# A change to a kernel

A Trainium2 kernel in raw Bass. Each change is traced through the code before it is run; then its result is given, and at the end why.

## The inputs

From the reference program:

~~~python
kernel_name = 'mk_gps_d2_gnn_r16_5f9f5f'
~~~

The reference program's inputs, by name, type and shape:

~~~text
x: float32 [6250, 256]
src: int32 [100000]
dst: int32 [100000]
L0_gnn_W: float32 [256, 256]
L0_mix_W_qkv: float32 [256, 384]
L0_mix_W_out: float32 [128, 256]
L0_mix_b_out: float32 [256]
L0_ffn_gate_w: float32 [256, 16]
L0_ffn_gate_b: float32 [16]
L0_ffn_w1: float32 [16, 256, 512]
L0_ffn_b1: float32 [16, 512]
L0_ffn_w2: float32 [16, 512, 256]
L0_ffn_b2: float32 [16, 256]
L0_ffn_gamma: float32 [256]
L0_ffn_beta: float32 [256]
L1_gnn_W: float32 [256, 512]
L1_gnn_b: float32 [256]
L1_mix_Wq: float32 [256, 256]
L1_mix_bq: float32 [256]
L1_mix_Wk: float32 [256, 256]
L1_mix_bk: float32 [256]
L1_mix_Wv: float32 [256, 256]
L1_mix_bv: float32 [256]
L1_mix_Wo: float32 [256, 256]
L1_mix_bo: float32 [256]
L1_mix_W1: float32 [256, 1024]
L1_mix_b1: float32 [1024]
L1_mix_W2: float32 [1024, 256]
L1_mix_b2: float32 [256]
L1_mix_ln1_g: float32 [256]
L1_mix_ln1_b: float32 [256]
L1_mix_ln2_g: float32 [256]
L1_mix_ln2_b: float32 [256]
L1_ffn_attention_mask: float32 [8, 1, 1, 256]
L1_ffn_wr: float32 [256, 1]
L1_ffn_br: float32 [1]
L1_ffn_w1: float32 [256, 1024]
L1_ffn_b1: float32 [1024]
L1_ffn_w2: float32 [1024, 256]
L1_ffn_b2: float32 [256]
~~~

## The kernel

This version passes the check below. Parts that the changes do not touch are left out, as marked.

~~~python
from contextlib import ExitStack
import concourse.bass as bass
from concourse import mybir
ALU = mybir.AluOpType
ACT = mybir.ActivationFunctionType
AX_X = mybir.AxisListType.X
F32 = mybir.dt.float32
F32R = mybir.dt.float32r
BF16 = mybir.dt.bfloat16
I32 = mybir.dt.int32
U32 = mybir.dt.uint32
RMAX = bass.bass_isa.ReduceOp.max
ds = bass.ds
P = 128
D = 256
# ... lines 16 to 26 left out
KVW = 257
# ... lines 28 to 43 left out
def after(eng, sem, n):
    if isinstance(n, int) and n <= 0:
        return
    eng.wait_ge(sem, n)
# ... lines 48 to 93 left out
def cycled(eng, step, n, of, peel=None):
# ... lines 95 to 102 left out
class Scope:
# ... lines 104 to 114 left out
    def banks(self, name, n, *shape):
        return [self.bank(f"{name}{i}", *shape) for i in range(n)]
# ... lines 117 to 165 left out
class Kernel:
# ... lines 167 to 178 left out
    def build(self, stages=99):
        nc = self.nc
        with ExitStack() as ctx:
# ... lines 182 to 184 left out
            self.XT = s.sb("XT", [P, KB, ROWS])
            self.ident = s.sb("ident", [P, P])
            self.ones = s.sb("ones", [P, P])
            self.before = s.sb("before", [P, P])
# ... lines 189 to 238 left out
    def layer0_front(self):
        nc = self.nc
        with ExitStack() as ctx:
            s = self.scope(ctx, "l0")
            self.M = s.sb("M", [P, KB, D])
            self.W0 = s.sb("W0", [P, KB, 2 * D])
# ... lines 245 to 254 left out
    def front_stage(self):
        nc, io = self.nc, self.io
        X, XT = self.X, self.XT
# ... lines 258 to 264 left out
        S = NX - 2 * NE
# ... lines 266 to 272 left out
        with ExitStack() as ctx:
# ... lines 274 to 306 left out
            turned = s.banks("turned", 2, KB, P)
            h_ps = s.banks("h_ps", NH, 2, D)
# ... lines 309 to 315 left out
            with nc.Block() as block:
                @block.sync
                def _(sp):
# ... lines 319 to 321 left out
                    sp.dma_start(self.ident[:, :], io["ident"]).then_inc(consts_in, 16)
# ... lines 323 to 325 left out
                    sp.dma_start(self.W0[:, :, :], io["l0_w"].rearrange("(b p) n -> p b n", p=P)).then_inc(w_in, 16)
# ... lines 327 to 362 left out
                def _(pool):
# ... lines 364 to 367 left out
                    nc.gpsimd.tensor_copy(spread_low[:, LOW:2 * LOW], self.ident[0:LOW, 0:LOW]).then_inc(spread_ready, 1)
# ... lines 369 to 385 left out
                def _(act):
# ... lines 387 to 390 left out
                    def copy_xt(t, p):
                        after(act, turned_ready, t + 1)
                        nc.scalar.copy(XT[:, :, ds(t * P, P)], turned[p][:, :, :]).then_inc(xt_kept, 1)
# ... lines 394 to 519 left out
                def _(pe):
# ... lines 521 to 527 left out
                    def turn(t, p):
                        after(pe, xn_ready, t + 1)
                        after(pe, xt_kept, t - 1)
                        for b in range(KB):
                            last = nc.tensor.transpose(turned[p][:, b, :], xn[p][:, b * P:(b + 1) * P], self.ident[:, :])
                        last.then_inc(turned_ready, 1)
                    def project(t):
# ... lines 535 to 543 left out
                        for c in range(KB):
                            last = nc.tensor.matmul(h_ps[i % NH][:, t % 2, :], XT[:, c, t * P:(t + 1) * P], self.W0[:, c, 0:D],
# ... lines 546 to 574 left out
                        for k in range(2):
                            project(2 * (NE + i + 1) + k)
                    turn(T - 1, 0)
                    for t in range(2 * (NE + AHEAD // 2 + 1), T):
                        project(t)
    def gather_stage(self):
        nc, io = self.nc, self.io
        X = self.X
        NB = 8
        NG = 4
        NH = 8
        NA = 4
        NS = 4
        NP = 2
        LAG = 4
        PT = 2 * GE
        PAIRS = G // 2
        with ExitStack() as ctx:
            s = self.scope(ctx, "gcn")
            msg = [self.XN[:, i * GE * D:(i + 1) * GE * D].rearrange("p (c d) -> p c d", d=D) for i in range(NB)]
            hot = [s.sb(f"hot{i}", [P, GE, P]) for i in range(NH // 2)]
            lo_hot = [s.sb(f"lo_hot{i}", [P, P, PT], BF16) for i in range(NS // 2)]
            hi_eq = [s.sb(f"hi_eq{i}", [P, T, PT], BF16) for i in range(2)]
            hi_hot = [s.sb(f"hi_hot{i}", [P, T, PT], BF16) for i in range(NS // 2)]
            seen_sb = [s.sb(f"seen_sb{i}", [P, PT * T], I32) for i in range(2)]
            tile_no = [s.sb(f"tile_no{i}", [P, PT * T]) for i in range(2)]
            last_seen = s.sb("last_seen", [P, PT * T])
            last_tile = s.sb("last_tile", [P, PT * T])
            bits = lo_hot[0][:, :, :].rearrange("p n c -> p (n c)").bitcast(I32)[:, 0:PT * T]
            steps = s.sb("steps", [P, 2])
            rest = self.XN[:, NB * GE * D:]
            two_of = lambda i: rest[:, 2 * G * i:2 * G * (i + 1)].rearrange("p (k g) -> p k g", k=2)
            one_of = lambda i: rest[:, G * i:G * (i + 1)]
            scale, tile_f, mask, reach_f = [two_of(i) for i in range(4)]
            taken = 2 * G
            for i in range(NH // 2):
                hot.append(rest[:, taken:taken + GE * P].rearrange("p (c n) -> p c n", n=P))
                taken += GE * P
            for i in range(NS // 2):
                lo_hot.append(rest[:, taken:taken + P * PT // 2].bitcast(BF16).rearrange("p (n c) -> p n c", c=PT))
                taken += P * PT // 2
                hi_hot.append(rest[:, taken:taken + T * PT // 2].bitcast(BF16).rearrange("p (n c) -> p n c", c=PT))
                taken += T * PT // 2
            keys = rest[:, taken:taken + P]
            values = rest[:, taken + P:taken + 2 * P + 1]
            qc = rest[:, taken:taken + D]
            xt = [piece.rearrange("p (b n) -> p b n", b=KB) for piece in (rest[:, taken + 2 * P + 1:taken + 2 * P + 1 + D], s.sb("xt1", [P, D])[:, :])]
            taken += 2 * P + 1 + D
            assert NB * GE * D + taken <= T * KVW
            CW = 512
            NC = -(-N_NODES // CW)
            SLOTS = (0, 1, 2, 4, 5, 6)
            NK = len(SLOTS)
            KQ = (T - 1) // NK
            CHUNKED = 2
            ATT = CHUNKED + KQ
            PLAIN = ATT + KQ
            assert KQ * NK == T - 1 and NK % 2 == 0 and PLAIN < G // NB and NC + 2 < CHUNKED * NB
            wk = lambda b: self.W0[:, b, D:D + P]
            wq_t = self.W0[:, 0, 0:D]
            w_out = self.W0[:, 1, 0:D]
            b_out = self.W0[0:1, 0, D:2 * D]
            less_max = s.sb("less_max", [1, P])
            chunk_max = s.sb("chunk_max", [P, NC])
            key_max = s.sb("key_max", [P, 1])
            k_sum = s.sb("k_sum", [P, 1])
            k_inv = s.sb("k_inv", [P, 1])
            tile_i = two_of(4).bitcast(I32)
            of_tile = two_of(5)[0:T, :, :]
            least, width, narrow = [one_of(i) for i in (12, 13, 14)]
            last_one, moved = [one_of(i) for i in (12, 13)]
            least_i = one_of(15).bitcast(I32)
            dinv_t = rest[0:T, 16 * G:16 * G + P]
            spare = [h[0:1, :, :].rearrange("p c n -> p (c n)") for h in hot[1:4]]
            row_of = lambda i: spare[i // 2][:, G * (i % 2):G * (i % 2 + 1)]
            wide, tiles, pairs, upto = [row_of(i) for i in range(4)]
            rank, zero_row = [rest[0:1, 16 * G + P + G * i:16 * G + P + G * (i + 1)] for i in range(2)]
            column = s.sb("column", [1, G], I32)
            wide_tab = s.sb("wide_tab", [1, G, 4], I32)
            n_wide = s.sb("n_wide", [1, 1], I32)
# ... lines 655 to 661 stand in the diff
            ctx_ps = tab_bank[:, 0:P + 1]
            side = s.bank("side")
            sides = [side, tab_bank]
            tile_no_in = s.sem("tile_no_in")
            w_in = s.sem("w_in")
            b_in = s.sem("b_in")
            chunk_done = s.sem("chunk_done")
            chunk_taken = s.sem("chunk_taken")
            max_turned = s.sem("max_turned")
            max_ready = s.sem("max_ready")
            ones_ready = s.sem("ones_ready")
            xt_ready = s.sem("xt_ready")
            kv_done = s.sem("kv_done")
            kv_taken = s.sem("kv_taken")
            ctx_ready = s.sem("ctx_ready")
            ctx_chain = s.sem("ctx_chain")
            qc_done = s.sem("qc_done")
            m_done = s.sem("m_done")
            add_done = s.sem("add_done")
            attended = s.sem("attended")
            chain = s.sem("chain")
            turned = s.sem("turned")
            dinv_t_ready = s.sem("dinv_t_ready")
            tab_done = s.sem("tab_done")
            msg_in = s.sems("msg_in", NB)
            hot_ready = s.sem("hot_ready")
            src_hot = s.sem("src_hot")
            hi_ready = s.sem("hi_ready")
            summed = s.sem("summed")
            added = s.sem("added")
            seen_ready = s.sem("seen_ready")
            seen_copied = s.sem("seen_copied")
            step_ready = s.sem("step_ready")
            tile_no_ready = s.sem("tile_no_ready")
            lasts_kept = s.sem("lasts_kept")
            wide_idx_ready = s.sem("wide_idx_ready")
            wide_in = s.sem("wide_in")
            wide_base = s.sem("wide_base")
            wide_hot = s.sem("wide_hot")
            wide_summed = s.sem("wide_summed")
            wide_added = s.sem("wide_added")
            def wide_word(eng, g, k, low, high):
                return eng.value_load(wide_tab[0:1, ds(g, 1), k:k + 1].rearrange("a b c -> a (b c)"), min_val=low, max_val=high)
            def edge_tiles(g):
                return -(-N_EDGES // P) - GE * g if isinstance(g, int) and g == G - 1 else GE
            def wide_count(eng):
                return eng.value_load(n_wide[0:1, 0:1], min_val=0, max_val=G)
            def wide_groups(eng, body, n):
                with eng.If(n > 0):
                    with eng.Fori(0, G) as g:
                        first = wide_word(eng, g, 0, 0, T - 1)
                        end = wide_word(eng, g, 1, 0, T)
                        with eng.If(first < end):
                            off = wide_word(eng, g, 2, 0, (G + 1) * T)
                            no = wide_word(eng, g, 3, 0, G)
                            body(g, first, end, off, no)
                        eng.sem_inc(self.passed, 1)
                    eng.sem_inc(self.passed, 1)
            with nc.Block() as block:
                @block.sync
                def _(sp):
                    for i in range(2):
                        sp.dma_start(tile_no[0][:, i * GE * T:(i + 1) * GE * T], io["tile_no"][i]).then_inc(tile_no_in, 16)
                    sp.dma_start(wq_t, io["l0_wq_t"]).then_inc(w_in, 16)
                    sp.dma_start(w_out, io["l0_w_out"]).then_inc(w_in, 16)
                    sp.wait_ge(tile_no_in, 32)
                    sp.wait_ge(w_in, 32)
                    sp.wait_ge(ctx_ready, 1)
                    sp.dma_start(b_out, io["l0_vecs"][0:1, :]).then_inc(b_in, 16)
                    sp.wait_ge(b_in, 16)
                @block.scalar
                def _(act):
                    act.wait_ge(tile_no_in, 32)
                    act.wait_ge(step_ready, 2)
                    nc.scalar.activation(tile_no[1][:, :], tile_no[0][:, :], ACT.Identity, bias=steps[:, 0:1]).then_inc(tile_no_ready, 1)
                    def place(h, k):
                        after(act, src_hot, 2 * h + 2)
                        after(act, seen_ready, h - NS + 1)
                        nc.scalar.activation(hi_hot[k % NS][:, :, :], hi_eq[k % 2][:, :, :], ACT.Copy, scale=self.spot).then_inc(hi_ready, 1)
                    def keep_seen(h, k):
# ... lines 742 to 747 left out
                    def copy_xt(t, p):
                        nc.scalar.copy(xt[p][:, :, :], self.XT[:, :, ds(t * P, P)]).then_inc(xt_ready, 1)
# ... lines 750 to 815 left out
                def _(dve):
# ... lines 817 to 876 left out
                    def add_up(g, b, q, seen_so_far=0):
                        after(dve, summed, g + 1)
                        after(dve, added, 2 * g)
                        after(dve, attended, seen_so_far)
                        for k in range(2):
                            x = X[:, ds(cols[0] + k * D, D)]
                            nc.vector.scalar_tensor_tensor(x, acc[b % NA][:, :], scale[:, k, ds(g, 1)], x, ALU.mult, ALU.add).then_inc(added, 1)
# ... lines 884 to 895 left out
                    def add_attention(t, p, n, m):
                        after(dve, add_done, n)
                        after(dve, added, m)
                        x = X[:, ds(t * D, D)]
                        nc.vector.tensor_tensor(x, x, sides[p][:, 0:D], ALU.add).then_inc(attended, 1)
                    def turn(q, b, done=0):
                        late = (NB * q + b - LAG, (b - LAG) % NB, q + (b - LAG) // NB)
                        have = not isinstance(q, int) or late[0] >= 0
                        ahead = not isinstance(q, int) or NB * q + b < G
                        if have:
                            columns(*late)
                        if ahead:
                            sources(NB * q + b, b, q)
                            targets(NB * q + b, b, q)
                        if have:
                            add_up(*late, done)
                            last_edges(*late)
                    for g in range(CHUNKED * NB):
                        turn(g // NB, g % NB)
                        if 2 <= g < NC + 2:
                            chunk(g - 2)
                        if g == NC + 2:
                            dve.wait_ge(chunk_taken, NC)
                            nc.vector.tensor_reduce(key_max[:, :], chunk_max[:, :], AX_X, ALU.max).then_inc(max_ready, 1)
                    dve.wait_ge(max_turned, 1)
                    nc.vector.tensor_scalar(less_max[:, :], side[0:1, 0:P], -1.0, None, ALU.mult).then_inc(max_ready, 1)
                    with dve.Fori(CHUNKED, ATT) as q:
                        for b in range(NB):
                            turn(q, b)
                    dve.wait_ge(ctx_ready, 1)
                    nc.vector.tensor_copy(k_sum[:, :], ctx_ps[:, P:P + 1]).then_inc(ctx_chain, 1)
                    dve.wait_ge(ctx_chain, 1)
                    nc.vector.reciprocal(k_inv[:, :], k_sum[:, :]).then_inc(ctx_chain, 1)
                    dve.wait_ge(ctx_chain, 2)
                    nc.vector.tensor_scalar(keys[:, :], ctx_ps[:, 0:P], k_inv[:, 0:1], SCALE0, ALU.mult, ALU.mult).then_inc(ctx_chain, 1)
                    dve.wait_ge(ctx_chain, 3)
                    nc.vector.tensor_tensor(values[:, 0:P], keys[:, :], self.same_head[:, :], ALU.mult).then_inc(ctx_chain, 1)
                    dve.wait_ge(qc_done, 1)
                    nc.vector.tensor_copy(qc[:, :], side[:, 0:D]).then_inc(ctx_chain, 1)
                    dve.wait_ge(m_done, 1)
                    nc.vector.tensor_copy(self.M[:, :, :], side[:, :].rearrange("p (b d) -> p b d", d=D)).then_inc(ctx_chain, 1)
                    dve.sem_inc(attended, 1)
                    with dve.Fori(ATT, PLAIN) as q:
                        for b in range(NB):
                            t = NK * (q - ATT) + sum(x < b for x in SLOTS)
                            turn(q, b, t + 1)
                            if b in SLOTS:
                                add_attention(t, SLOTS.index(b) % 2, t + 2, 2 * (NB * q + b - LAG + 1))
                    add_attention(T - 1, 0, T + 1, 2 * (NB * PLAIN - LAG))
                    dve.wait_ge(attended, T + 1)
                    with dve.Fori(PLAIN, G // NB) as q:
                        for b in range(NB):
                            turn(q, b)
                    n_groups = wide_count(dve)
                    for g in range(G // NB * NB, G):
                        turn(g // NB, g % NB)
                    for g in range(G - LAG, G):
                        last_edges(g, g % NB, g // NB)
                    dve.wait_ge(lasts_kept, 2 * PAIRS)
                    link(nc.vector.tensor_scalar(bits[:, :], last_seen[:, :].bitcast(I32), 23, None, ALU.logical_shift_right))
                    link(nc.vector.scalar_tensor_tensor(last_seen[:, :], last_tile[:, :], 256.0, bits[:, :], ALU.mult, ALU.add))
                    nc.vector.tensor_reduce(self.last_edge[:, :], last_seen[:, :].rearrange("p (c t) -> p t c", c=PT), AX_X, ALU.max)
                    for g in range(G - LAG, G):
                        columns(g, g % NB, g // NB)
                        add_up(g, g % NB, g // NB)
                    dve.wait_ge(added, 2 * G)
                    def add_wide(g, first, end, off, no):
                        with dve.Fori(first, end) as j:
                            after(dve, wide_summed, j + off + 1)
                            nc.vector.tensor_scalar(iota_j[:, :], self.iota[:, :], tile_base[:, ds(j, 1)], None, ALU.add).then_inc(wide_base, 1)
                            after(dve, wide_base, j + off + 1)
                            nc.vector.tensor_tensor(hot[0][:, :, :], self.dstF[:, ds(GE * g, GE)].unsqueeze(2).broadcast_to([P, GE, P]),
                                                    iota_j[:, :].unsqueeze(1).broadcast_to([P, GE, P]), ALU.is_equal).then_inc(wide_hot, 1)
                            after(dve, wide_summed, j + off + 2)
                            nc.vector.scalar_tensor_tensor(X[:, ds(j * D, D)], acc[0][:, :], self.dinv[:, ds(j, 1)], X[:, ds(j * D, D)],
                                                           ALU.mult, ALU.add).then_inc(wide_added, 1)
                            after(dve, wide_added, j + off + 1)
                    for ready in (wide_base, wide_hot, wide_added):
                        dve.sem_inc(ready, T)
                    wide_groups(dve, add_wide, n_groups)
                @block.tensor
                def _(pe):
                    pe.sem_inc(wide_summed, T + 1)
                    nc.tensor.transpose(tab[0:T, 0, 0:P], self.dinv[:, :], self.ident[:, :]).then_inc(turned, 1)
                    pe.wait_ge(dinv_t_ready, 1)
                    nc.tensor.matmul(tab[:, :, :], dinv_t[:, :], of_tile[:, :, :], start=True, stop=True).then_inc(tab_done, 1)
                    def sum_up(g, b, q):
                        n = edge_tiles(g)
                        after(pe, msg_in[b], 16 * GE * q + 16 * n)
                        after(pe, hot_ready, g + 1)
                        after(pe, added, 2 * (g - NA + 1))
# ... lines 987 to 992 stand in the diff
                        for c in range(PT):
                            last = nc.tensor.matmul(seen[k % NP][:, c * T:(c + 1) * T], lo_hot[k % NS][:, :, c], hi_hot[k % NS][:, :, c], start=True, stop=True)
                        last.then_inc(seen_ready, 1)
                    def groups(q, n):
                        for b in range(n):
# ... lines 998 to 1003 stand in the diff
                        for b in range(KB):
                            last = nc.tensor.matmul(sides[c % 2][:, 0:w], wk(b), self.XT[:, b, c * CW:c * CW + w], start=(b == 0), stop=(b == KB - 1))
                        last.then_inc(chunk_done, 1)
                    def keys_and_values(n, p, rows):
                        after(pe, xt_ready, n)
                        after(pe, kv_taken, n - 1)
                        for b in range(KB):
                            nc.tensor.matmul(side[0:rows, 0:2 * P], xt[p][:, b, 0:rows], self.W0[:, b, D:2 * D], start=(b == 0), stop=False)
                        nc.tensor.matmul(side[0:rows, 0:P], self.ones[0:1, 0:rows], less_max[:, :], start=False, stop=True).then_inc(kv_done, 1)
                    def context(n, rows):
                        after(pe, kv_taken, n)
                        nc.tensor.matmul(ctx_ps[:, :], keys[0:rows, :], values[0:rows, :], start=isinstance(n, int), stop=False)
                    def attention(n, p):
                        after(pe, xt_ready, T + 1 + n)
                        after(pe, attended, n - 1)
                        for b in range(KB):
                            nc.tensor.matmul(sides[p][:, 0:D], xt[p][:, b, :], self.M[:, b, :], start=(b == 0), stop=False)
                        nc.tensor.matmul(sides[p][:, 0:D], self.ones[0:1, :], b_out, start=False, stop=True).then_inc(add_done, 1)
                    for g in range(CHUNKED * NB):
                        b, q = g % NB, g // NB
                        sum_up(g, b, q)
                        if b % 2 == 1:
                            see(g // 2, b // 2)
                        if g < NC:
                            key_chunk(g)
                    pe.wait_ge(max_ready, 1)
                    nc.tensor.matmul(side[0:1, 0:P], key_max[:, :], self.ident[:, :], start=True, stop=True).then_inc(max_turned, 1)
                    pe.wait_ge(max_ready, 2)
                    keys_and_values(1, 1, LAST)
                    context(1, LAST)
                    with pe.Fori(CHUNKED, ATT) as q:
                        for b in range(NB):
                            n = NK * (q - CHUNKED) + sum(x < b for x in SLOTS) + 2
                            if b in SLOTS:
                                keys_and_values(n, SLOTS.index(b) % 2, P)
                            sum_up(NB * q + b, b, q)
                            if b % 2 == 1:
# ... lines 1041 to 1046 stand in the diff
                    nc.tensor.matmul(side[:, 0:D], values[:, 0:P], wq_t, start=True, stop=True).then_inc(qc_done, 1)
                    pe.wait_ge(ctx_chain, 5)
                    for b in range(KB):
                        last = nc.tensor.matmul(side[:, b * D:(b + 1) * D], qc[:, b * P:(b + 1) * P], w_out, start=True, stop=True)
                    last.then_inc(m_done, 1)
                    pe.wait_ge(ctx_chain, 6)
                    pe.wait_ge(b_in, 16)
                    pe.sem_inc(add_done, 1)
                    attention(1, 0)
                    with pe.Fori(ATT, PLAIN) as q:
                        for b in range(NB):
                            sum_up(NB * q + b, b, q)
                            if b % 2 == 1:
                                see(NB // 2 * q + b // 2, b // 2)
# ... lines 1061 to 1066 stand in the diff
                    for h in range(G // NB * NB // 2, PAIRS):
                        see(h, h % NS)
                    for g in range(G // NB * NB, G):
                        sum_up(g, g % NB, g // NB)
                    def sum_wide(g, first, end, off, no):
                        after_alone(pe, self.passed, wide_in, 16 * GE * (no + 1))
                        with pe.Fori(first, end) as j:
                            after(pe, wide_hot, j + off + 1)
                            for c in range(GE):
                                last = nc.tensor.matmul(acc[0][:, :], hot[0][:, c, :], msg[0][:, c, :], start=(c == 0), stop=(c == GE - 1))
                            last.then_inc(wide_summed, 1)
                    pe.wait_ge(added, 2 * G)
                    wide_groups(pe, sum_wide, n_groups)
    def moe_stage(self):
        nc = self.nc
        with ExitStack() as ctx:
            s = self.scope(ctx, "moe")
            half = KB * F0 + FB0 * D
            places = [self.held[0][:, half * i:half * (i + 1)] for i in range(2)]
            self.w1 = [w[:, 0:KB * F0].rearrange("p (b n) -> p b n", b=KB) for w in places]
            self.w2 = [w[:, KB * F0:half].rearrange("p (f d) -> p f d", d=D) for w in places]
            self.b2 = [s.sb(f"b2{i}", [P, D]) for i in range(2)]
            self.b1 = s.sb("b1", [P, E * FB0])
            self.beta = s.sb("beta", [P, D])
            self.rank_of = s.sb("rank_of", [P, 2 * T])
            self.start_of = s.sb("start_of", [P, 2 * T])
            self.gap_e = s.sb("gap_e", [P, T])
            self.listed = s.sb("listed", [P, MAX_TILES + 2], I32)
            self.gate()
            nc.clear_and_free_semaphores(nc.allocated_since(self.early_sems))
            nc.all_engine_barrier()
            self.experts(s)
    def weights(self, eng, e, p):
        io = self.io
        eng.dma_start(self.w1[p][:, :, :], io["e_w1"][ds(e, 1)].rearrange("o (b p) n -> p (o b) n", p=P)).then_inc(self.w_in[p], 16)
        eng.dma_start(self.w2[p][:, :, :], io["e_w2"][ds(e, 1)].rearrange("o (b p) n -> p (o b) n", p=P)).then_inc(self.w_in[p], 16)
        eng.dma_start(self.b2[p][:, :], spread(io["e_b2"][ds(e, 1), :], P)).then_inc(self.w_in[p], 16)
    def busy(self, bank, count):
        ones = self.ones[:, :].bitcast(BF16)
        for _ in range(count):
            self.nc.tensor.matmul(bank[:, :].rearrange("p (k n) -> p k n", k=2), ones[:, 0:P], ones.unsqueeze(1).broadcast_to([P, 2, 2 * P]), start=True, stop=True)
    def gate(self):
        nc, io = self.nc, self.io
        X = self.X
        XN = self.XN
        CT = 7
        C = T // CT
        PC = 2 * CT
        HB = 4
        marks, tile_words = C * PC * P // 2, PC * MAX_TILES
        assert C * CT == T and marks + (HB - 1) * tile_words <= KB * ROWS and PC % 2 == 0
        with ExitStack() as ctx:
            s = self.scope(ctx, "gate")
            gate_w = s.sb("gate_w", [P, KB, E])
            gate_b = s.sb("gate_b", [P, E])
            iota = s.sb("iota", [P, P])
            early = s.sb("early", [P, E])
            st = self.held[1][:, KB * F1 + FB1 * D - 6 * T:KB * F1 + FB1 * D].rearrange("p (t k) -> p t k", k=6)
            mv = s.sb("mv", [P, T, 2])
            sd = s.sb("sd", [P, T])
            rs = s.sb("rs", [P, T])
            shift = s.sb("shift", [P, T])
            xxt = [s.sb(f"xxt{i}", [P, KB, P]) for i in range(2)]
            logits = s.sb("logits", [P, CT, E])
            less = s.sb("less", [P, CT, E])
            marked = s.sb("marked", [P, CT, E])
            number = s.sb("number", [P, CT])
            top_v = s.sb("top_v", [P, 2, T])
            gap = s.sb("gap", [P, T])
            pick = s.sb("pick", [P, C, 2, CT, E], BF16)
            taken = s.sb("taken", [P, C + 1, CT + 1, E], BF16)
            ones = s.sb("ones", [P, P], BF16)
            before = s.sb("before", [P, P], BF16)
            own_rank = s.sb("own_rank", [P, 2, CT, E])
            whole = s.sb("whole", [P, PC], I32)
            lane_i = s.sb("lane_i", [P, PC], I32)
            window_i = s.sb("window_i", [P, PC], I32)
            lane = s.sb("lane", [P, C, PC])
            window = s.sb("window", [P, C, PC])
            iota_b = s.sb("iota_b", [P, P], BF16)
            iota_2 = s.sb("iota_2", [P, MAX_TILES, 2], BF16)
            flat = self.XT[:, :, :].rearrange("p b n -> p (b n)")
# ... lines 1149 to 1166 left out
            turned = s.banks("turned", 2, KB, P)
            logit_ps = s.banks("logit_ps", 2, CT, E)
            rank_ps = s.banks("rank_ps", 2, CT, E)
# ... lines 1170 to 1182 left out
            with nc.Block() as block:
# ... lines 1184 to 1428 left out
                def _(pe):
                    def turn(t):
                        pe.wait_ge(xn_ready, t + 1)
                        after(pe, xxt_ready, t - 1)
                        for b in range(KB):
                            last = nc.tensor.transpose(turned[t % 2][:, b, :], XN[:, KVW * t + P * b:KVW * t + P * b + P], self.ident[:, :])
# ... lines 1435 to 1476 left out
    def experts(self, s):
# ... lines 1478 to 1480 left out
        if True:
# ... lines 1482 to 1499 left out
            hid_ps = s.banks("hid_ps", 2, FB0 // 2, P)
# ... lines 1501 to 1520 left out
            with nc.Block() as block:
# ... lines 1522 to 1665 left out
                def _(pe):
                    def turn(i):
                        after(pe, xs_ready, i + 1)
                        after(pe, xst_ready, i)
                        for b in range(KB):
                            last = nc.tensor.transpose(turned[:, b, :], xs[:, b * P:(b + 1) * P], self.ident[:, :])
# ... lines 1672 to 1709 left out
    def combine_stage(self):
        nc, io = self.nc, self.io
        X, XT = self.X, self.XT
        XN = self.XN
        with ExitStack() as ctx:
# ... lines 1715 to 1730 left out
            q_phi = XT[:, :, :].rearrange("p b n -> p (b n)")
# ... lines 1732 to 1735 left out
            turned = s.banks("turned", 2, KB, P)
            kq_ps = s.banks("kq_ps", 2, 2 * D)
# ... lines 1738 to 1742 left out
            acc = s.banks("acc", KB, KVW)
# ... lines 1744 to 1776 left out
            with nc.Block() as block:
# ... lines 1778 to 1847 left out
                def _(dve):
# ... lines 1849 to 1903 left out
                    for b in range(KB):
                        nc.vector.tensor_copy(sums[:, b, :], acc[b][:, 0:D]).then_inc(sums_kept, 1)
                        nc.vector.tensor_copy(k_sums[:, b:b + 1], acc[b][:, D:KVW]).then_inc(k_sums_ready, 1)
# ... lines 1907 to 1922 left out
                def _(pe):
# ... lines 1924 to 1926 left out
                    for b in range(KB):
                        last = nc.tensor.transpose(z_ps[:, b * P:(b + 1) * P], bq[:, b:b + 1].broadcast_to([P, P]), self.ident[:, :])
                    last.then_inc(q_row_done, 1)
                    def turn(t, p, h):
                        after(pe, xn_ready, t + 1)
                        after(pe, xt_ready, t - 1)
                        for b in range(KB):
                            last = nc.tensor.transpose(turned[p][:, b, :], xn[p][:, b * P:(b + 1) * P], self.ident[:, :])
                        last.then_inc(turned_ready, 1)
                    def sum_kv(t, p, h):
# ... lines 1937 to 1940 left out
                        for b in range(KB):
                            last = nc.tensor.matmul(acc[b][:, :], k_phi[p][0:rows, b * P:(b + 1) * P], XN[0:rows, ds(t * KVW, KVW)], start=first, stop=stop)
# ... lines 1943 to 1960 left out
                    for q in range(KB):
                        for b in range(KB):
                            last = nc.tensor.transpose(turned[q][:, b, :], sums[:, b, q * P:(q + 1) * P], self.ident[:, :])
# ... lines 1964 to 1966 left out
                    for b in range(KB):
                        last = nc.tensor.transpose(u_ps[:, b * P:(b + 1) * P], k_sums[:, b:b + 1].broadcast_to([P, P]), self.ident[:, :])
# ... lines 1969 to 1979 left out
    def attend_stage(self):
        nc, io = self.nc, self.io
        X, XT = self.X, self.XT
        XN = self.XN
        NH = D // HEAD
        with ExitStack() as ctx:
# ... lines 1986 to 1988 left out
            q_phi = XT[:, :, :].rearrange("p b n -> p (b n)")
# ... lines 1990 to 2016 left out
            hid_ps = s.banks("hid_ps", 2, FB1 // 2, P)
# ... lines 2018 to 2031 left out
            with nc.Block() as block:
# ... lines 2033 to 2175 left out
                def _(pe):
                    def turn_o(t, p, h):
                        after(pe, o_ready, t + 1)
                        after(pe, ot_ready, t)
                        for b in range(KB):
                            last = nc.tensor.transpose(o_ps[:, b, :], o[:, b * P:(b + 1) * P], self.ident[:, :])
                        last.then_inc(o_turned, 1)
                    def turn_xp(t, p, h):
                        after(pe, xp_ready, t + 1)
                        after(pe, xpt_ready, t)
                        for b in range(KB):
                            last = nc.tensor.transpose(xp_ps[:, b, :], xp[p][:, b * P:(b + 1) * P], self.ident[:, :])
# ... lines 2188 to 2217 left out
    def select_stage(self):
        nc, io = self.nc, self.io
        with ExitStack() as ctx:
# ... lines 2221 to 2259 left out
            lane_hot = self.XT[:, 0, 0:TP * P // 2].bitcast(BF16).rearrange("p (c n u) -> p c n u", n=P, u=2)
# ... lines 2261 to 2266 left out
            NB = 4
# ... lines 2268 to 2278 left out
            turned = s.banks("turned", 2, KB, P)
            hid_ps = s.banks("hid_ps", 2, FB1 // 2, P)
            f_ps = s.banks("f_ps", 2, D)
# ... lines 2282 to 2286 left out
            added = s.sems("added", NB)
            with nc.Block() as block:
# ... lines 2289 to 2297 left out
                def _(pool):
# ... lines 2299 to 2306 left out
                    def put(t):
                        rows = min(P, KEEP - t * P)
                        pool.wait_ge(yw_ready, t + 1)
                        nc.gpsimd.indirect_dma_start(self.out, bass.IndirectOffsetOnAxis(node[0:rows, t:t + 1], 0), yw[t % NB][0:rows, :], None,
                                                     compute_op=ALU.add).then_inc(added[t % NB], 16)
# ... lines 2312 to 2316 left out
                    for b in range(NB):
                        pool.wait_ge(added[b], 16 * ((KT - b + NB - 1) // NB))
# ... lines 2319 to 2339 left out
                def _(dve):
# ... lines 2341 to 2417 left out
                    def scale(t, b, q):
                        after(dve, y_ready, t + 1)
                        after(dve, w_ready, t + 1)
                        after(dve, added[b], 16 * q)
# ... lines 2422 to 2424 left out
                def _(pe):
# ... lines 2426 to 2445 left out
                    def front(t, b, q):
# ... lines 2447 to 2449 left out
                        for c in range(KB):
                            last = nc.tensor.transpose(turned[p][:, c, :], xs[b][:, c * P:(c + 1) * P], self.ident[:, :])
# ... lines 2452 to 2469 left out
def _layout(inputs):
# ... lines 2471 to 2511 left out
    a["ident"] = np.eye(P, dtype=np.float32)
# ... lines 2513 to 2544 left out
~~~

## The check

Each version is built for the chip and then run in the instruction-level simulator with its race detector on. The run must end, and the outputs must be finite and agree with the reference within bounds. A version can fail by a data race, a semaphore race, a deadlock, NaN or inf, wrong values, a read of memory that it has not written, or a refusal by the build. The simulator fills memory that was never written with NaN and refuses most reads of bytes that still belong to an earlier tile.

## Change 1, to the kernel above

~~~diff
--- before.py
+++ after.py
@@ -655,7 +655,8 @@
             tile_base = s.sb("tile_base", [P, T])
             iota_j = hot[1][:, 0, :]
             wide_idx = s.sb("wide_idx", [P, GE], I32)
-            acc = s.banks("acc", NA, D)
+            acc_bank = s.banks("acc", NA, 2, D)
+            acc = [x[:, 0, :] for x in acc_bank]
             seen = s.banks("seen", NP, PT * T)
             tab_bank = s.bank("tab")
             tab = tab_bank[:, 0:2 * G].rearrange("p (k g) -> p k g", k=2)
@@ -987,6 +988,9 @@
                         for c in range(n):
                             last = nc.tensor.matmul(acc[b % NA][:, :], hot[b % NH][:, c, :], msg[b][:, c, :], start=(c == 0), stop=(c == n - 1))
                         last.then_inc(summed, 1)
+                    def stay_busy(b):
+                        for _ in range(3):
+                            nc.tensor.matmul(acc_bank[b % NA][:, 1, :], self.ident[:, :], self.W0[:, 0, 0:D], start=True, stop=True)
                     def see(h, k):
                         after(pe, hi_ready, h + 1)
                         after(pe, lasts_kept, 2 * (h - NP + 1))
@@ -998,6 +1002,7 @@
                             sum_up(NB * q + b, b, q)
                             if b % 2 == 1:
                                 see(NB // 2 * q + b // 2, b // 2)
+                            stay_busy(b)
                     def key_chunk(c):
                         w = min(CW, N_NODES - c * CW)
                         after(pe, chunk_taken, c - 1)
@@ -1041,6 +1046,7 @@
                                 see(NB // 2 * q + b // 2, b // 2)
                             if b in SLOTS:
                                 context(n, P)
+                            stay_busy(b)
                     nc.tensor.matmul(ctx_ps[:, :], self.M[0:1, 0, 0:P], self.M[0:1, 0, 0:P + 1], start=False, stop=True).then_inc(ctx_ready, 1)
                     pe.wait_ge(w_in, 32)
                     pe.wait_ge(ctx_chain, 4)
@@ -1061,6 +1067,7 @@
                             if b in SLOTS:
                                 j = SLOTS.index(b)
                                 attention(NK * (q - ATT) + j + 2, (j + 1) % 2)
+                            stay_busy(b)
                     with pe.Fori(PLAIN, G // NB) as q:
                         groups(q, NB)
                     n_groups = wide_count(pe)
~~~

### Trace

1. Diff hunks in order.
 - `acc_bank = s.banks("acc", NA, 2, D)`, with `acc` redefined as half 0 of each of four banks.
 - New `stay_busy(b)`: three matmuls into half 1 of `acc_bank[b % NA]`, reading `self.ident` and `self.W0[:, 0, 0:D]`. It increments and waits on nothing.
 - Calls at the end of each trip in `groups` (PLAIN loop), in the `Fori(CHUNKED, ATT)` loop and in the `Fori(ATT, PLAIN)` loop.

2. Does the space fit? A bank tile is now 2 x 256 x 4 = 2048 bytes, exactly one bank. The printed banks are acc 4, seen 2, tab 1 and side 1, which is 8. No bank is added. `acc[b % NA][:, :]` is still a [P, 256] view at offset 0, so `sum_up`, `add_up`, `sum_wide` and `add_wide` keep their shapes.

3. Are the new operands legal? The stationary operand is `ident` [128,128] in SBUF, the moving one [128,256] in SBUF, and the output is 256 fp32 columns at byte 1024 of one bank. K, M and N agree, and both inputs are the default-typed tiles that the passing matmuls also take. Legal.

4. Does `start=True` on half 1 damage half 0? The Trainium skill says that a first matmul clears the status bits of the whole bank but not the data. `sum_up(g)` has closed its chain with `stop=(c == n - 1)` before `stay_busy(b)` is issued, and the next chain in that bank, g+4, opens with `start=(c == 0)`. Matmuls keep program order. No partial sum is open, so the values survive. Other open chains live elsewhere: the context chain is in `tab_bank`.

5. Who writes `self.W0[:, 0, 0:D]` during this stage? `wq_t = self.W0[:, 0, 0:D]` is exactly the same range. The sync block issues `sp.dma_start(wq_t, io["l0_wq_t"]).then_inc(w_in, 16)`, and `w_out` goes to `W0[:, 1, 0:D]`. So the moving operand of `stay_busy` is the destination of a DMA in flight in this Block.

6. Which wait orders the tensor engine after that DMA? The printed one is `pe.wait_ge(w_in, 32)`, and it stands after the `Fori(CHUNKED, ATT)` loop and after the `ctx_ready` matmul. First trip: q = 2, b = 0, g = 16. The engine has waited for `dinv_t_ready`, `msg_in`, `hot_ready`, `added`, `hi_ready`, `lasts_kept`, `chunk_taken`, `max_ready`, `xt_ready` and `kv_taken`, then issues `stay_busy(0)`. None of those is `w_in`.

7. Can an indirect chain close it? The scalar block starts with `act.wait_ge(tile_no_in, 32)`, which counts the two `tile_no` DMAs, not `wq_t`. Both are issued by `sp` ahead of `wq_t`, and the Trainium skill states that DMAs from one queue do not complete in order, and only the full semaphore count shows that data has landed. In any case `tile_no` is the earlier one, so its completion says nothing of the later `wq_t`. `sp` itself waits for `w_in` and then `ctx_ready`; its next signal is `b_in`, which the PE awaits only after the loop. On the printed lines, no signal derived from `w_in` reaches the PE by q = 2. Some Pool, DVE and ACT lines are left out, but the printed PE code places its own `w_in` wait directly before the first legitimate use of `wq_t`. The read in the first loop and the DMA write are unordered: a data race, first met at g = 16.

8. Middle trips, q from ATT: `w_in` is already awaited, so the W0 read is ordered there. The row-0 DMA to `b_out` covers columns D to 2D and does not overlap.

9. Is the bank itself safe? `last.then_inc(summed, 1)` fires before `stay_busy`. DVE then does `after(dve, summed, g + 1)` and reads half 0 of the same bank while the three matmuls may write half 1. In the ATT loop `add_attention` waits `add_done` for attention issued about at g+1, before `add_up(g)` runs in turn g+4, which orders them. In the PLAIN loop no such wait is printed: DVE needs only `summed >= g + 1`. The lag of four makes overlap in time unlikely, yet orders nothing. The Trainium skill calls for guarding PSUM by bank and quadrant, not by address, so disjoint columns do not save it.

10. Deadlock? `stay_busy` changes no count and waits for nothing, so every total holds.

11. Weighing: two unordered pairs. The W0 read against the `wq_t` DMA comes first and lacks a wait on every schedule; the PE write against the DVE read of one bank comes second. In time the DMA has probably landed by g = 16, and half 1 is never consumed, so output values would likely be right. The forecast is that the race detector reports a data race.

Verdict before the run: it fails with a data race (chance of passing: 7 in 100).

### Result

The version failed with a data race.

~~~text
RaceCondition: Single-core race (core 0)
READ(l0_W0) without proper synchronization with prior op WRITE(l0_W0) that updates gcn_w_in to 16, but this READ only waited on gcn_w_in >= 0. The prior op is SDMA packets on HWDGE queue of SP (qSPDynamicHW) engines 0,1,2,3,4,5,6,7,8,9,10,11,12,13,14,15 (#54 on engine 0).
Prior Instruction I-2038 :  SP DMACopy out=[dt.float32@l0_W0_set:[[1024, 128], [1, 256]]] in=[dt.float32@in_l0_wq_t_set:[[256, 128], [1, 256]]] queue=qSPDynamicHW mode=Copy oob_is_err=True cce_op=AluOpType.bypass single_packet=False ant_dge_precooked=True  update:S[gcn_w_in]+=16
Current Instruction I-7921 :  PE Matmult out=[dt.float32@gcn_acc0_set+256:[[512, 128], [1, 256]]] in=[dt.float32@l0_W0_set:[[1024, 128], [1, 256]], dt.float32@all_ident_set:[[128, 128], [1, 128]]] start_tensor_calc=True stop_tensor_calc=True tile_size=(128, 128) tile_position=(0, 0) 
~~~

## Trying a fix

Steps 5 to 7 found it: PE Matmult I-7921 reads `l0_W0` columns 0 to 255 with `gcn_w_in` awaited only to 0, while DMA I-2038 fills them. A repair needs settled operand columns; step 9's unguarded PSUM bank also needs PE's `added` wait.

~~~diff
--- before.py
+++ after.py
@@ -989,7 +989,8 @@
                             last = nc.tensor.matmul(acc[b % NA][:, :], hot[b % NH][:, c, :], msg[b][:, c, :], start=(c == 0), stop=(c == n - 1))
                         last.then_inc(summed, 1)
-                    def stay_busy(b):
+                    def stay_busy(g, b):
+                        after(pe, added, 2 * (g - NA + 1))
                         for _ in range(3):
-                            nc.tensor.matmul(acc_bank[b % NA][:, 1, :], self.ident[:, :], self.W0[:, 0, 0:D], start=True, stop=True)
+                            nc.tensor.matmul(acc_bank[b % NA][:, 1, :], self.ident[:, :], self.W0[:, 0, D:2 * D], start=True, stop=True)
                     def see(h, k):
                         after(pe, hi_ready, h + 1)
@@ -1000,8 +1001,8 @@
                     def groups(q, n):
                         for b in range(n):
+                            stay_busy(NB * q + b, b)
                             sum_up(NB * q + b, b, q)
                             if b % 2 == 1:
                                 see(NB // 2 * q + b // 2, b // 2)
-                            stay_busy(b)
                     def key_chunk(c):
                         w = min(CW, N_NODES - c * CW)
@@ -1042,4 +1043,5 @@
                             if b in SLOTS:
                                 keys_and_values(n, SLOTS.index(b) % 2, P)
+                            stay_busy(NB * q + b, b)
                             sum_up(NB * q + b, b, q)
                             if b % 2 == 1:
@@ -1047,5 +1049,4 @@
                             if b in SLOTS:
                                 context(n, P)
-                            stay_busy(b)
                     nc.tensor.matmul(ctx_ps[:, :], self.M[0:1, 0, 0:P], self.M[0:1, 0, 0:P + 1], start=False, stop=True).then_inc(ctx_ready, 1)
                     pe.wait_ge(w_in, 32)
@@ -1062,4 +1063,5 @@
                     with pe.Fori(ATT, PLAIN) as q:
                         for b in range(NB):
+                            stay_busy(NB * q + b, b)
                             sum_up(NB * q + b, b, q)
                             if b % 2 == 1:
@@ -1068,5 +1070,4 @@
                                 j = SLOTS.index(b)
                                 attention(NK * (q - ATT) + j + 2, (j + 1) % 2)
-                            stay_busy(b)
                     with pe.Fori(PLAIN, G // NB) as q:
                         groups(q, NB)
~~~

Columns D to 2D are already read by `keys_and_values`; their only printed writer, `b_out`, follows `ctx_ready` and precedes the awaited `b_in`. The extra matmuls now precede each `sum_up` under its own `added` count, so DVE has left the bank and `summed` covers them. The same wait stood next in program order, so no deadlock appears. The remaining risk is a writer of those columns on a left-out line, which looks small. Chance of passing: 88 in 100.

The patched version passed the check.

The run confirms that the two edits together pass; the patched version was not run on a chip, and neither edit ran alone. The patch cures the fault and keeps three fillers per trip, moved ahead of `sum_up`. "only printed writer" holds within this stage: the front stage's DMA fills all of `self.W0`. "stood next in program order" is false: the `msg_in` and `hot_ready` waits came first, with no PE signal between.

## Why change 1 failed

The deciding rule comes from the message and from step 7: a reader of a DMA's bytes must be ordered with the DMA, as by a wait for its full completion count. In the kernel before the change the reader of `wq_t`, the `qc_done` matmul, follows `pe.wait_ge(w_in, 32)`.

For the reported pair only the checker objects: the products go to half 1 of `acc_bank`, which nothing reads, and the DMA's bytes are unaffected (not run). The same filler has a second, unreported hazard on a PSUM bank that could harm a chip.

The trace in hindsight. The forecast was right. Steps 5 to 7 decided it; step 7 rested partly on left-out Pool, DVE and ACT lines, and the message settles that doubt.

Step 9 says "DVE needs only `summed >= g + 1`". `add_up` also has `after(dve, added, 2 * g)`, though DVE itself makes that count, so the PE stays unordered.

Step 9 leaves out the `Fori(CHUNKED, ATT)` loop, where `add_up` has no other printed wait on the PE either. Its bank conflict stays not run. Step 9's ordering for the ATT loop also misses the fillers of its last trip at b = 6 and 7: the last `attention` before them is issued at b = 6 ahead of `stay_busy(6)`, and their `add_up` runs in the PLAIN loop with no later printed wait on the PE than `summed`. The patched version lacks the conflict: the fillers follow `after(pe, added, 2 * (g - NA + 1))` and precede the chain whose `last` increments `summed`.

To carry over. When filler matmuls borrow an existing buffer as operand, list the DMAs that refill its bytes in that stage. Check for each one that every filler that reads those bytes either follows a wait for its full count or is ordered before the DMA is issued, as the patched fillers of the first loop are before the `b_out` DMA through `ctx_ready`. Also check that no filler writes a PSUM bank between the increment that releases the bank's reader and the wait that shows the reader has finished.
